# A change to a kernel

A Trainium2 kernel in Tile. Each change is traced through the code before it is run; then its result is given, and at the end why.

## The inputs

From the reference program:

~~~python
kernel_name = 'mk_conv_seq_d2_conv_nchw512_64207e'
def setup_inputs(seed: int = 0):
    np.random.seed(seed)
    _w = jnp.asarray
    def _rec_inputs():
        import jax
        import jax.numpy as jnp
        _gk = jax.random.key(seed)
        x = -0.0002928 + 1 * jax.random.normal(jax.random.fold_in(_gk, 1), (8, 512, 32, 32), jnp.float32)
        return x
    x = _rec_inputs()
    def _L0_conv_setup():
        import jax, jax.numpy as jnp
        import numpy as np
        GROUPS = 8
        N_HEADS = 8
        EPS = 1e-05
        key = jax.random.key(seed)
        ks = jax.random.split(key, 3)
        B, C, H, W = (8, 512, 32, 32)
        x = jax.random.normal(ks[0], (B, C, H, W), dtype=jnp.float32)
        qkv_w = jax.random.normal(ks[1], (3 * C, C), dtype=jnp.float32) * (1.0 / np.sqrt(C))
        proj_w = jax.random.normal(ks[2], (C, C), dtype=jnp.float32) * (1.0 / np.sqrt(C))
        return {'x': x, 'norm_gamma': jnp.ones((C,), jnp.float32), 'norm_beta': jnp.zeros((C,), jnp.float32), 'qkv_w': qkv_w, 'qkv_b': jnp.zeros((3 * C,), jnp.float32), 'proj_w': proj_w, 'proj_b': jnp.zeros((C,), jnp.float32)}
    _L0_conv_all = _L0_conv_setup()
    _L0_conv_in = {k: v for k, v in _L0_conv_all.items() if k in ('norm_gamma', 'norm_beta', 'qkv_w', 'qkv_b', 'proj_w', 'proj_b', )}
    del _L0_conv_all
    def _L1_conv_setup():
        import jax, jax.numpy as jnp
        import numpy as np
        EPS = 1e-05
        GROUPS = 8
        NUM_HEADS = 8
        def _group_norm(x, w, b):
            B, C, H, W = x.shape
            xg = x.reshape(B, GROUPS, -1)
            mean = xg.mean(axis=-1, keepdims=True)
            var = xg.var(axis=-1, keepdims=True)
            xn = ((xg - mean) * jax.lax.rsqrt(var + EPS)).reshape(B, C, H, W)
            return xn * w[None, :, None, None] + b[None, :, None, None]
        key = jax.random.key(seed)
        ks = jax.random.split(key, 6)
        C = 512
        s = 1.0 / np.sqrt(C)
        return {'x': jax.random.normal(ks[0], (8, C, 32, 32), dtype=jnp.float32), 'gn_w': jnp.ones((C,), jnp.float32), 'gn_b': jnp.zeros((C,), jnp.float32), 'wq': jax.random.normal(ks[1], (C, C), jnp.float32) * s, 'bq': jnp.zeros((C,), jnp.float32), 'wk': jax.random.normal(ks[2], (C, C), jnp.float32) * s, 'bk': jnp.zeros((C,), jnp.float32), 'wv': jax.random.normal(ks[3], (C, C), jnp.float32) * s, 'bv': jnp.zeros((C,), jnp.float32), 'wp': jax.random.normal(ks[4], (C, C), jnp.float32) * s, 'bp': jnp.zeros((C,), jnp.float32)}
    _L1_conv_all = _L1_conv_setup()
    _L1_conv_in = {k: v for k, v in _L1_conv_all.items() if k in ('gn_w', 'gn_b', 'wq', 'bq', 'wk', 'bk', 'wv', 'bv', 'wp', 'bp', )}
    del _L1_conv_all
    return {
        "x": x,
        "L0_conv_norm_gamma": _L0_conv_in["norm_gamma"],
        "L0_conv_norm_beta": _L0_conv_in["norm_beta"],
        "L0_conv_qkv_w": _L0_conv_in["qkv_w"],
        "L0_conv_qkv_b": _L0_conv_in["qkv_b"],
        "L0_conv_proj_w": _L0_conv_in["proj_w"],
        "L0_conv_proj_b": _L0_conv_in["proj_b"],
        "L1_conv_gn_w": _L1_conv_in["gn_w"],
        "L1_conv_gn_b": _L1_conv_in["gn_b"],
        "L1_conv_wq": _L1_conv_in["wq"],
        "L1_conv_bq": _L1_conv_in["bq"],
        "L1_conv_wk": _L1_conv_in["wk"],
        "L1_conv_bk": _L1_conv_in["bk"],
        "L1_conv_wv": _L1_conv_in["wv"],
        "L1_conv_bv": _L1_conv_in["bv"],
        "L1_conv_wp": _L1_conv_in["wp"],
        "L1_conv_bp": _L1_conv_in["bp"],
    }
~~~

## The kernel

This version passes the check below. Parts that the changes do not touch are left out, as marked.

~~~python
from collections import deque
from contextlib import ExitStack
import concourse.bass as bass
import concourse.tile as tile
from concourse import mybir
from concourse._compat import with_exitstack
from concourse.masks import make_identity
F32 = mybir.dt.float32
BF16 = mybir.dt.bfloat16
I32 = mybir.dt.int32
AF = mybir.ActivationFunctionType
ALU = mybir.AluOpType
# ... lines 13 to 15 left out
DRAM = bass.MemoryType.DRAM
P = 128
B, C, H, W = 8, 512, 32, 32
# ... lines 19 to 24 left out
NC = C // P
NT = S // P
HALF = S // 2
# ... lines 28 to 31 left out
LEAD = 2
RP = 32
NQ = P // RP
CH = C // 2
A11, S3, A12, A22, S1, S2, S4 = range(7)
NW = 7
K, V, Q, O = range(4)
FACTOR = {1: A11, 2: A12, 3: S4, 4: A22, 5: S1, 6: S2, 7: S3}
ORDER = (1, 5, 6, 2, 7, 3, 4)
OUTER = (1, 2, 6, 5, 7, 3, 4)
LAST_ORDER = (1, 5, 6, 7, 2, 3, 4)
QT = HALF // 2
RING = 6
# ... lines 45 to 53 stand in the diff
        at = layer * NVEC + which + cc
        return self.vec_sb[:, at : at + 1]
def make_constants(nc, const, env, vecs):
    env.vec_sb = const.tile([P, 2 * NVEC], F32, name="vec_sb")
# ... lines 58 to 61 left out
    for g in range(P // gsize):
        sl = slice(g * gsize, (g + 1) * gsize)
# ... lines 64 to 70 left out
):
    nc = tc.nc
    xpool = ctx.enter_context(tc.tile_pool(name="xpool", bufs=2))
    acts = ctx.enter_context(tc.tile_pool(name="acts", bufs=1))
    epool = ctx.enter_context(tc.tile_pool(name="epool", bufs=PARTS + RING))
    apool = ctx.enter_context(tc.tile_pool(name="apool", bufs=2))
    small = ctx.enter_context(tc.tile_pool(name="small", bufs=2))
    dram = ctx.enter_context(tc.tile_pool(name="dram", bufs=2, space=DRAM))
    wdram = ctx.enter_context(tc.tile_pool(name="wdram", bufs=1, space=DRAM))
    ps, turns = {}, [0]
    out_bias = acts.tile([P, 2, NC], F32, name="out_bias")
    out_step = acts.tile([P, 2, 2], F32, name="out_step")
    bias_step = acts.tile([P, 2, 2, 2], F32, name="bias_step")
    lmax = acts.tile([RP, 2, RP], F32, name="lmax")
    nc.gpsimd.memset(lmax, 1.0)
    rmax = acts.tile([RP, 2, RP], F32, name="rmax")
    nc.gpsimd.memset(rmax, 1.0)
    jobs = [(b0 + i, layer) for b0 in range(0, B, 2) for layer in range(2) for i in range(2)]
    xs = {}
    todo = []
    clock = [0.0]
    def later(delay, fn):
        todo.append((clock[0] + delay, fn))
    def advance(us):
        clock[0] += us
        due = sorted((t for t in todo if t[0] <= clock[0]), key=lambda t: t[0])
        for t in due:
            todo.remove(t)
            t[1]()
    def banks(half, use):
        if half in ps:
            ps.pop(half)[0].__exit__(None, None, None)
        turns[0] += 1
        guard = tc.tile_pool(
            name=f"ps{half}_{turns[0]}", bufs=2 if use == "two" else 1, space=PSUM,
            side=("left", "right")[half], reuse_waits="tile",
        )
        ps[half] = (guard, guard.__enter__())
# ... lines 109 to 112 left out
    def raw_block(layer, which, i, j):
        if which == O:
            w, at = wp[layer], 0
        else:
            w, at = wqkv[layer], {Q: 0, K: C, V: 2 * C}[which]
        cols = slice(at + i * CH, at + (i + 1) * CH)
        return w[j * CH : (j + 1) * CH, cols].rearrange("(cc p) o -> p cc o", p=P)
    factors, deep, begins = {}, {}, []
    def load_blocks(w, layer, which):
        for i in range(2):
            for j in range(2):
                nc.sync.dma_start(w[:, 2 * j + i], raw_block(layer, which, i, j))
    def factor(w, part):
        if part == 0:
            nc.vector.tensor_add(w[:, S1], w[:, S3], w[:, A22])
        elif part == 1:
            nc.vector.tensor_sub(w[:, S2], w[:, S1], w[:, A11])
        elif part == 2:
            nc.vector.tensor_sub(w[:, S3], w[:, A11], w[:, S3])
        else:
# ... lines 133 to 143 stand in the diff
        if not plan or len(held) == RING:
            return
        key = plan.popleft()
        n, which, o = key
        layer = jobs[n][1]
        w = epool.tile([P, NW, P], F32, tag="e", name=f"w_{which}_{n}_{o}")
        held[key] = w
        if (which, layer, o) in deep:
            nc.sync.dma_start(w, deep[which, layer, o])
        else:
            if o in BLOCK:
                src = raw_block(layer, which, *BLOCK[o])
            else:
                src = factors[which, layer][:, FACTOR[o]]
            nc.sync.dma_start(wide(w), src)
            if which != V:
                raw.add(key)
    def prepare(key):
# ... lines 162 to 164 left out
        n, which, o = key
        w = held[key]
        for part in range(4):
            factor(w, part)
# ... lines 169 to 191 stand in the diff
    def wide(w):
        return w.rearrange("p a b -> p (a b)")[:, : 2 * CH].rearrange("p (cc o) -> p cc o", cc=2)
    def x_tile(b):
        xs[b] = xpool.tile([P, NC, S], F32, tag="x", name=f"x_{b}")
        return xs[b]
    def load_x(b):
        for cc in range(NC):
            nc.sync.dma_start(xs[b][:, cc, :], x[b, cc * P : (cc + 1) * P, :])
    class Norm:
        def __init__(self, n):
            b, layer = jobs[n]
# ... lines 203 to 229 left out
        def sums_alone(self, cc):
            off, mv = self.off[:, cc : cc + 1], self.mv[:, cc, :]
            def first():
# ... lines 233 to 235 left out
            return first, lambda: nc.vector.tensor_scalar(mv, mv, 1.0 / S, None, ALU.mult)
# ... lines 237 to 244 left out
        def groups(self):
# ... lines 246 to 257 left out
            for h in range(2):
                src = dg[h * NC : (h + 1) * NC].rearrange("c k -> (c k)").unsqueeze(0)
# ... lines 260 to 263 left out
        def factors(self, chunks):
# ... lines 265 to 269 left out
        def apply(self, cc, cols=slice(0, S), scalar=True):
            to_, x, one = xn[0][:, cc, cols], xs[self.b][:, cc, cols], slice(cc, cc + 1)
# ... lines 272 to 279 left out
        def by_products(self, c, half, tag):
            dev = small.tile([P, 1], F32, tag="dev", name=f"dev_{c}", bufs=2)
            one = slice(c, c + 1)
            mean, mul, off = self.mr[:, one, 0], self.mul[:, one], self.off[:, one]
            box = []
# ... lines 285 to 306 left out
    def norm_steps(n):
# ... lines 308 to 310 left out
        def factors():
# ... lines 312 to 322 left out
        steps = [norm.groups, factors] + [lambda cc=cc: norm.apply(cc) for cc in range(NC)]
# ... lines 324 to 384 left out
    def half_phase(n, which, group, order):
        steps = []
        begins.clear()
        for i in range(2):
            by = {b: bank(i, b, f"{b}_{which}_{n}_{i}") for b in ("zyuv", "uvzy")[i]}
            product, put5, put, begin = group(i)
# ... lines 391 to 394 left out
        for o in order:
            key = (n, which, o)
            turns = (1, 0) if o == order[-1] and n > 0 else (0, 1)
            def first(o=o, i=turns[0]):
# ... lines 399 to 407 left out
    def v_phase(n, order, first=None):
        vt[0] = acts.tile([P, NT, C], F32, tag="v", name=f"v_{n}")
        dst, src = vt[0], xn[0]
        def group(i):
            s5 = epool.tile([P, 2, HALF], F32, tag="e", name=f"s5_{n}_{i}")[:, 0, :]
            begun = []
            def one(o, ps, ti, cc, start):
# ... lines 415 to 432 left out
            def put(oh, sh, ps):
                t0 = sh * NT // 2 + 2 * i
                to_ = dst[:, t0 : t0 + 2, oh * CH : (oh + 1) * CH]
                if sh == 0:
                    nc.scalar.copy(to_, tokens(ps))
                else:
                    nc.vector.tensor_add(to_, tokens(ps), tokens(s5))
            return product, lambda ps: nc.scalar.copy(s5, ps), put, begin
        return half_phase(n, V, group, order)
    def sums_of_four(r, slots):
        def blk(a, b):
            return r[:, a, b * QT : (b + 1) * QT]
        def first():
# ... lines 446 to 450 left out
        return first, second
    class OutputSums:
        def __init__(self, n):
            self.n, self.src, self.at = n, qt[0], {}
        def steps(self, c):
            def first():
# ... lines 457 to 460 left out
                elif c == 3:
                    slots = []
                    for i in range(2):
                        t = apool.tile([P, HALF], F32, tag="px", name=f"os_{n}_{c}_{i}")
# ... lines 465 to 473 left out
                self.pair = sums_of_four(right(self.src, to[0], OUTER[c]), slots)
                self.pair[0]()
            return [first, lambda: self.pair[1]()]
    def deep_phases(n, extra, outs=None, early=()):
        dst = {}
        with_v = n >= DEEP_V
        kinds = ((V,) if with_v else ()) + ((O,) if outs else ()) + (K, Q)
        chains = [(which, o) for which in kinds for o in (OUTER_V if which == V else OUTER)]
# ... lines 482 to 488 stand in the diff
                if key in holds:
                    holds[key] -= 1
                    if holds[key] == 0:
                        del holds[key]
        def p_tile(key, name, uses):
            while len(holds) >= PARTS:
                assert values or outer
                next_work(len(chains), True)
            holds[key] = uses
            return epool.tile([P, 2, HALF], F32, tag="e", name=name)
        def spend(us):
# ... lines 500 to 516 stand in the diff
            elif extra and extra[0][0] <= c - base and room > 0.65:
                us, fn = 0.65, extra.popleft()[1]
            else:
                return False
            fn()
            spend(us)
            return True
        def pump(c, limit):
            while free_at[0] < clock[0] + AHEAD and next_work(c, limit=limit):
                pass
# ... lines 527 to 534 stand in the diff
                (0.0, 20.0, 2, 0.7, c2[1]), (0.0, 21.5, 3, 0.75, c3[0]), (0.0, 22.5, 3, 0.7, c3[1]),
                (0.0, 25.5, 4, 1.14, combined[1]), (0.0, 27.5, 4, 0.75, c4[0]),
                (0.0, 28.5, 4, 0.7, c4[1]), (27.0, 30.5, 5, 0.75, c5[0]), (27.0, 31.5, 5, 0.7, c5[1]),
                (0.0, 33.0, 6, 1.14, combined[2]), (31.0, 34.5, 6, 0.75, c6[0]),
                (31.0, 35.5, 6, 0.7, c6[1]),
            ):
                planned.append((since, by, for_, us, fn))
        def job(which):
            return n - 1 if which == O else n
        fives = {}
        def quarter(which, oh, sh):
            if which == V:
                return vt[0][:, 4 * sh : 4 * sh + 4, oh * CH : (oh + 1) * CH]
            return dst[which][:, 2 * oh : 2 * oh + 2, sh * HALF : (sh + 1) * HALF]
        def begin(c):
            which, o = chains[c]
            m = job(which)
            b, layer = jobs[m]
            if o == OUTER[0] and which in (K, Q):
                name = "k" if which == K else "q"
                dst[which] = acts.tile([P, NC, S], F32, tag=name, name=f"{name}_{n}")
                (kt if which == K else qt)[0] = dst[which]
            if c + 2 < len(chains):
                ahead, oo = chains[c + 2]
                prepare((job(ahead), ahead, oo))
            if which == O and not with_v and c in (3, 4):
                soon.extend(outs.steps(c + 2))
            if which == O:
                while any(for_ <= c - base for _, _, for_, _, _ in planned):
                    planned.popleft()[-1]()
            if which == V and c == 1:
                vt[0] = acts.tile([P, NT, C], F32, tag="v", name=f"v_{n}")
            if which == O or o not in PLACE:
                uses = {1: 2, 6: 2, 5: 2, 7: 2}.get(o, 1) if which == O else 2 if o == 1 else 1
                e = p_tile((which, o), f"p_{n}_{c}", uses)
                if which == V:
                    e = e.rearrange("p a (b c) -> p (a b) c", b=2)
            else:
                e = quarter(which, *PLACE[o])
            tiles[which, o] = e
            s5 = small.tile([P, QT], F32, tag="s5", name=f"s5_{n}_{c}", bufs=3)
            fives[which, o] = s5
            half = (c + len(chains)) % 2
            ends = c + 1 == len(chains)
            names = "yvzu" if ends else ("vyuz", "zyuv")[(c // 2) % 2]
            z, y, u, w = (bank(half, b, f"{b}d_{n}_{c}")[:, :QT] for b in names)
            if which == O:
                r = right(outs.src, to[0], o)
# ... lines 583 to 595 left out
            def bias(oo):
# ... lines 597 to 599 left out
                if which == O:
# ... lines 601 to 604 left out
                if o == 3:
                    return bias_step[:, layer, int(which == Q), oo : oo + 1]
                return env.vec(layer, BK if which == K else BQ, oc)
            def product(i, ps, start):
                if which == V:
                    for ti in range(2):
                        tokens = slice(ti * P, (ti + 1) * P)
                        nc.tensor.matmul(
                            ps[:, tokens], moving[i][:, tokens], lhs[:, FACTOR[i], :],
# ... lines 614 to 616 left out
                nc.tensor.matmul(
                    ps, lhs[:, FACTOR[i], :], moving[i], start=start, stop=True,
                    skip_group_check=True,
                )
            def put(oo, ph, ps):
                if which == V:
                    nc.scalar.copy(
                        e[:, 2 * ph : 2 * ph + 2, oo * P : (oo + 1) * P],
                        ps.rearrange("p (t c) -> p t c", t=2),
                    )
                    return
                to_ = e[:, oo, ph * QT : (ph + 1) * QT]
                b = bias(oo)
                if ph == 0:
                    if b is None:
                        nc.scalar.copy(to_, ps)
                    else:
                        nc.scalar.activation(to_, ps, AF.Identity, bias=b)
                elif ends and oo == 1:
                    nc.scalar.activation(to_, ps, AF.Identity, bias=b)
                    nc.vector.tensor_add(to_, to_, s5)
                elif b is None:
                    nc.vector.tensor_add(to_, ps, s5)
                else:
                    nc.vector.scalar_tensor_tensor(to_, ps, b, s5, ALU.add, ALU.add)
            return chain(product, lambda ps: nc.scalar.copy(s5, ps), put, z, y, u, w)
        def end(c):
            which, o = chains[c]
            m = job(which)
            used((m, which, o))
            def p(k):
                return tiles[which, k]
            def add(to_, a, b, frees):
# ... lines 650 to 655 stand in the diff
                    to_ = p(o)[:, 2:4, :].rearrange("p t (o c) -> p t o c", o=2)
                    five = fives[V, o].rearrange("p (t c) -> p t c", t=2).unsqueeze(2)
                    nc.vector.tensor_add(to_, to_, five.to_broadcast([P, 2, 2, P]))
                def plus(to_, a):
# ... lines 660 to 670 stand in the diff
                    4: ((7, 4),),
                }.get(o, ()):
                    plus(*step)
                return
            if which == O:
                b, layer = jobs[m]
                xt = xs[b]
                def more(oh, sh, part, moved=False):
                    cols = slice(sh * HALF, (sh + 1) * HALF)
                    to_ = xt[:, 2 * oh : 2 * oh + 2, cols]
                    def go():
                        if moved:
                            nc.gpsimd.dma_start(to_, p(part), accum_op=ALU.add)
                        else:
                            nc.vector.tensor_add(to_, to_, p(part))
                        let_go((which, part))
                        parts[oh, sh] -= 1
                        waiting[oh, sh] -= 1
                        if layer == 1 and parts[oh, sh] == 0:
                            rows = slice(oh * CH, (oh + 1) * CH)
                            later(8.0 if moved else 2.0, lambda: nc.sync.dma_start(
# ... lines 692 to 697 stand in the diff
                        go()
                    else:
                        outer.append(go)
                        free.append(go)
                if o == 1:
                    more(0, 0, 1, m > 0)
                elif o == 2:
                    more(0, 0, 2, True)
                elif o == 6:
                    add(p(6), p(6), p(1), 1)
                    more(0, 1, 6)
                elif o == 5:
                    more(0, 1, 5)
                    more(1, 1, 5, m in (0, 2))
                elif o == 7:
# ... lines 713 to 715 left out
                elif o == 3:
                    more(0, 1, 3, True)
                elif o == 4:
# ... lines 719 to 722 left out
            }.get(o, ()):
                add(p(to_), p(to_), p(a), a)
        live, parts = {}, {(0, 0): 2, (0, 1): 3, (1, 1): 2, (1, 0): 2}
        waiting, free = dict.fromkeys(parts, 0), []
        soon, outer = deque(early), deque()
        def thunk(i, c, j):
            def go():
                if with_v and not began:
                    began.append(clock[0])
                    free_at[0] = clock[0] + TAIL
# ... lines 733 to 736 left out
                if with_v:
                    if chains[c][0] != V and order[j] in (7, 3):
                        spend(0.38)
                    pump(c, limits[i] and clock[0] + limits[i])
                elif order[j] in (7, 3):
                    if soon:
                        soon.popleft()()
                    elif outer:
                        outer.popleft()()
                        while outer and outer[0] in free:
                            outer.popleft()()
                    elif extra and extra[0][0] <= c:
                        extra.popleft()[1]()
                if j == 6:
                    end(c)
                    if c + 1 == len(chains):
                        while outer:
                            outer.popleft()()
                        assert not values and not planned
                advance(takes(c))
            return go
        def takes(c):
            return 0.446 if chains[c][0] == V else 0.432
        for which, o in chains[:2]:
            prepare((job(which), which, o))
        at = sorted((7 * c + 2 * j, c, j) for c in range(len(chains)) for j in range(7))
        at = [(c, j) for _, c, j in at]
        c = len(chains) - 1
        at[-10:] = [
            (c, 0), (c - 1, 4), (c, 1), (c, 2), (c - 1, 5), (c - 1, 6), (c, 3), (c, 4), (c, 5), (c, 6)
# ... lines 767 to 773 stand in the diff
            limits.append(limit)
            if chains[c][0] != V and (LAST_ORDER if c + 1 == len(chains) else ORDER)[j] == 7:
                limit = takes(c) + SLACK
            if limit is not None:
                limit += takes(c)
        limits.reverse()
        return [thunk(i, c, j) for i, (c, j) in enumerate(at)], plan_sums
    def last_weights(n):
        w = acts.tile([P, NW, 2, CH], F32, tag="deep", name="w_last")
        nc.sync.dma_start(w, factors[O, jobs[n][1]])
        return w
    def last_right(sh, o):
        at = slice(sh * QT, (sh + 1) * QT)
# ... lines 787 to 791 left out
    def last_sums(sh):
        def start():
            if sh == 0:
                tx[0] = acts.tile([P, 3, 2, HALF], F32, tag="t", name="t_last")
            nc.vector.tensor_sub(last_right(sh, 5), last_right(sh, 7), last_right(sh, 1))
# ... lines 797 to 803 left out
    def last_proj(n, w, sh):
        b, layer = jobs[n]
        xt = xs[b]
        by = {t: bank(sh, t, f"{t}_last_{sh}") for t in ("zyuv", "uvzy")[sh]}
        z, y, u, w5 = (by[t] for t in "zyuv")
        def product(o, ps, start):
            r = last_right(sh, o)
            for oc in range(2):
                for cc in range(2):
                    nc.tensor.matmul(
                        ps[:, oc * QT : (oc + 1) * QT],
                        w[:, FACTOR[o], cc, oc * P : (oc + 1) * P], r[:, cc, :],
# ... lines 816 to 826 left out
        def put(oh, ph, ps):
            to_ = quarter(oh, ph)
            for a in range(2):
                oc = 2 * oh + a
                nc.vector.scalar_tensor_tensor(
                    to_[:, a], chunks(ps)[:, a], out_bias[:, layer, oc : oc + 1], to_[:, a],
                    ALU.add, ALU.add,
                )
                nc.sync.dma_start(
                    out[b, oc * P : (oc + 1) * P, sh * HALF + ph * QT : sh * HALF + (ph + 1) * QT],
                    to_[:, a],
                )
# ... lines 839 to 842 left out
    class Attention:
# ... lines 844 to 852 left out
        def scores(self, i, tag="sc"):
            n, q, k = self.n, self.q, self.k
            groups, steps, es = self.groups, self.steps, self.es
# ... lines 856 to 871 left out
        def add(self, i):
            g, kc = self.steps[i]
            first = 2 * self.pairs(g)
# ... lines 875 to 893 left out
        def values(self, i):
            n, v = self.n, self.v
            groups, steps, es, po = self.groups, self.steps, self.es, self.po
# ... lines 897 to 915 left out
        def take(self, g, middle=None):
            n, q = self.n, self.q
            hp, sh = self.groups[g]
            to_ = q[:, hp, sh * HALF : (sh + 1) * HALF]
            p = self.po.pop(g)
            px = apool.tile([P, HALF], F32, tag="px", name=f"px_{n}_{g}")
            nc.scalar.copy(px, p[:, 0, :])
            if middle is None:
                nc.vector.tensor_add(to_, p[:, 1, :], px)
                return
            middle()
            py = apool.tile([P, HALF], F32, tag="px", name=f"py_{n}_{g}")
            nc.scalar.copy(py, p[:, 1, :])
            nc.vector.tensor_add(to_, py, px)
        def reduce(self, g):
# ... lines 931 to 934 left out
            nc.vector.tensor_reduce(
                self.r[:, 0, m, :], self.acc.pop(g).rearrange("p j (b e) -> p (j b) e", e=RP), AX.X,
# ... lines 937 to 940 left out
            before = self.groups[g - 1]
# ... lines 942 to 945 left out
            r, first = self.r, slice(0, RP)
            ends = g + 1 == len(self.groups)
            lt = small.tile([RP, 2, RP], F32, tag="lt", name=f"lt_{n}_{g}", bufs=1)
            ri = small.tile([P, 2, 2, RP // 2], F32, tag="ri", name=f"ri_{n}_{g}", bufs=1)
            box = []
            def gather():
                for i in range(1, NQ):
                    src, to_ = r[i * RP : (i + 1) * RP, 0], r[first, i]
                    if ends:
                        nc.vector.tensor_copy(to_, src)
                    else:
                        nc.sync.dma_start(to_, src)
            def invert():
                inv = ri[first].rearrange("p m j b -> p m (j b)")
                nc.vector.tensor_reduce(lt, r[first].rearrange("p a m b -> p m b a"), AX.X, ALU.add)
                nc.vector.reciprocal(inv, lt)
                box.append(apool.tile([P, 2, HALF], F32, tag="rb", name=f"rb_{n}_{g}", bufs=1))
                if ends:
                    for i in range(1, NQ):
                        nc.vector.tensor_copy(
                            ri[i * RP : (i + 1) * RP, :, 0, :], ri[first, :, i * RP // HD, :]
                        )
                else:
# ... lines 969 to 973 left out
                    for j in range(2):
                        nc.sync.dma_start(
                            box[0][j * HD : (j + 1) * HD],
# ... lines 977 to 980 left out
            def spread():
                if ends:
                    nc.vector.transpose(
                        box[0].rearrange("p m (b e) -> p m b e", e=RP),
                        ri[:, :, 0, :].unsqueeze(3).to_broadcast([P, 2, RP // 2, RP]),
# ... lines 986 to 995 stand in the diff
            self.values(0)
            if 2 in chores:
                chores[2]()
# ... lines 999 to 1006 stand in the diff
                    self.add_pair(i - LEAD)
# ... lines 1008 to 1016 stand in the diff
                if i in chores:
                    chores[i]()
                advance(1.71)
# ... lines 1020 to 1030 left out
    def sums(n):
        def start():
            tx[0] = acts.tile([P, 3, 2, HALF], F32, tag="t", name=f"t_{n}")
            combine(xn[0], tx[0], 0)
        return [start] + [lambda part=part: combine(xn[0], tx[0], part) for part in (1, 2, 3)]
    def out_combines(n, outs):
        def start():
            to[0] = acts.tile([P, 4, 2, HALF], F32, tag="k", name=f"to_{n}")
            combine(outs.src, to[0], 0)
        def part(i):
            return lambda: combine(outs.src, to[0], i)
        return start, [part(i) for i in (1, 2, 3)]
    def out_sums(n, outs):
        start, parts = out_combines(n, outs)
        c0, c1, c2, c3, c4 = (outs.steps(c) for c in range(5))
        steps = c0 + [start] + c3 + c1 + [parts[0]] + c2 + [parts[1]] + c4 + [parts[2]]
        times = (0.1, 1.0, 2.5, 4.5, 5.5, 6.5, 7.5, 8.6, 14.0, 15.8, 16.5, 17.5, 19.2, 21.0)
        for at, step in zip(times, steps):
            later(at, step)
    def deep_steps(n):
        made = []
        def sums_(part, direct):
            if not made:
                made.append(True)
                d = acts.tile([P, 4, 7, QT], F32, tag="deep", name=f"deep_{n}")
                deep_x[0], deep_t[0] = d[:, :, :4, :], d[:, :, 4:, :]
            inner_sums(part, direct)
        return [
            lambda part=part, direct=direct: sums_(part, direct)
            for direct in (True, False) for part in range(4)
        ]
    def extend_plan(n):
        plan.extend((n, V, o) for o in (OUTER_V if n >= DEEP_V else ORDER))
        plan.extend((n - 1, O, o) for o in (OUTER if n >= DEEP_V else ORDER))
        plan.extend((n, which, o) for which in (K, Q) for o in OUTER)
    def make_out_bias(layer):
        rows, bvb = [], []
        def load():
            bvb.append(apool.tile([P, C], F32, tag="px", name=f"bvb_{layer}"))
            nc.sync.dma_start(bvb[0], bv[layer : layer + 1, :].to_broadcast([P, C]))
            for i in range(2):
                rows.append(apool.tile([P, 2, HALF], F32, tag="acc", name=f"rows_{layer}_{i}"))
                nc.sync.dma_start(
                    rows[i],
                    wrows[layer][i * CH : (i + 1) * CH].rearrange("(oc p) c -> p oc c", p=P),
                )
        def add_up(oc):
            r = rows[oc // 2][:, oc % 2, :]
            nc.vector.scalar_tensor_tensor(
                r, r, 1.0, bvb[0], ALU.mult, ALU.mult,
                accum_out=out_bias[:, layer, oc : oc + 1],
            )
            if oc == NC - 1:
                a0 = layer * NVEC + BP
                nc.vector.tensor_add(
                    out_bias[:, layer, :], out_bias[:, layer, :], env.vec_sb[:, a0 : a0 + NC]
                )
                nc.vector.tensor_sub(
# ... lines 1089 to 1109 stand in the diff
    def idle_products(half, tag, name, cols=HALF):
        nc.tensor.matmul(
            bank(half, tag, name)[:, :cols], env.blk,
            env.blk.unsqueeze(1).to_broadcast([P, HALF // P, P])[:, : cols // P],
# ... lines 1114 to 1122 left out
    def load_chunk(cc):
        for sh in range(2):
            cols = slice(sh * HALF, (sh + 1) * HALF)
            nc.sync.dma_start(xs[0][:, cc, cols], x[0, cc * P : (cc + 1) * P, cols])
    def load_block(w, which, i, j):
        nc.sync.dma_start(w[:, 2 * j + i], raw_block(0, which, i, j))
    v0 = acts.tile([P, NW, 2, CH], F32, tag="q", name="raw_v0")
    k0 = acts.tile([P, NW, 2, CH], F32, tag="k", name="raw_k0")
    q0 = x_tile(1).rearrange("p a s -> p (a s)")[:, : NW * 2 * CH].rearrange(
        "p (w c o) -> p w c o", w=NW, c=2
# ... lines 1133 to 1136 left out
    load_block(v0, V, 0, 0)
    load_chunk(2)
    load_chunk(3)
    for i, j in ((1, 0), (1, 1), (0, 1)):
        load_block(v0, V, i, j)
    load_blocks(k0, 0, K)
    load_blocks(q0, 0, Q)
    norm = Norm(0)
    xn[0] = acts.tile([P, NC, S], F32, tag="xn", name="xn_0")
    tx[0] = acts.tile([P, 3, 2, HALF], F32, tag="t", name="t_0")
    first = v_phase(0, (1, 5, 2, 6, 7, 3, 4), v0)
    quarter1, quarter2 = slice(0, QT), slice(QT, HALF)
    left, right_ = slice(0, HALF), slice(HALF, S)
# ... lines 1150 to 1155 left out
        for _ in range(2):
# ... lines 1157 to 1218 left out
    first[4]()
    combine(xn[0], tx[0], 1)
    factor(k0, 0)
    factor(v0, 2)
    first[5]()
    combine(xn[0], tx[0], 2)
    for part in (1, 2, 3):
        factor(k0, part)
    factor(v0, 3)
    combine(xn[0], tx[0], 3)
    store_factors(k0, 0, K)
    for layer in range(2):
        for i, which in enumerate((BK, BQ)):
# ... lines 1232 to 1236 left out
    def first_plan():
        plan.extend((0, which, o) for which in (K, Q) for o in OUTER)
        for _ in range(RING):
            fetch()
    for i, step in enumerate(deep_steps(0)):
        later(0.2 + 1.7 * i if i < 4 else 5.2 + 1.7 * i, step)
    later(5.0, first_plan)
    later(21.0, lambda: store_factors(v0, 0, V))
    for thunk in first[6:-1]:
        thunk()
    advance(0.0)
    rest = first[-1:]
    extra = deque((0, lambda part=part: factor(q0, part)) for part in range(4))
    extra.append((1, lambda: store_factors(q0, 0, Q)))
    load, bias_steps = make_out_bias(0)
    extra.append((6, load))
    extra.extend((9, fn) for fn in bias_steps)
    reads, steps = norm_steps(1)
    for n in range(-1, len(jobs)):
        last = n + 1 == len(jobs)
        outs = None
        if n >= 0:
            chores = {}
            def put(i, fn):
                while i in chores:
                    i += 1
                chores[i] = fn
            if last:
                w = last_weights(n)
# ... lines 1266 to 1277 stand in the diff
                if n == 0:
                    for i, fn in zip((3, 3, 4, 5, 6, 8, 10, 11, 12, 13, 15), reads):
                        put(i, fn)
                    at = (22, 30, 34, 35, 37, 38, 41, 44, 47, 50)
                elif n >= DEEP_V:
                    for i, fn in enumerate(reads):
                        put(3 + i, fn)
                    at = (18, 25, 26, 28, 30, 31, 33, 35, 37, 39)
                elif n + 1 == DEEP_V:
                    at = (10, 19, 22, 24, 26, 28, 30, 32, 35, 38)
                for i, fn in zip(at, steps + sums(n + 1)):
# ... lines 1289 to 1295 stand in the diff
                        put(at, fn)
                def begin_plan():
                    extend_plan(n + 1)
# ... lines 1299 to 1327 stand in the diff
                att.scores(0)
                att.scores(1)
                banks(1, "two")
                att.scores(2, "po")
                continue
            att.run(chores)
            banks(0, "one")
            banks(1, "one")
            if last:
                for i, fn in enumerate(last_sums(1)):
                    later(7.0 + 0.8 * i, fn)
                later(13.0, judge)
# ... lines 1340 to 1344 left out
            first = v_phase(n + 1, ORDER)
            for thunk in first[:-1]:
                thunk()
            rest = first[-1:]
# ... lines 1349 to 1358 stand in the diff
                    extra.extend((15, fn) for fn in reads)
        both, _ = deep_phases(n + 1, extra, outs, deep_first[:4] if outs else ())
        both[0]()
        rest[0]()
        if n < 0:
            later(22.0, lambda: load_x(1))
        for thunk in both[1:]:
            thunk()
        banks(0, "two")
        att = Attention(n + 1)
        att.scores(0)
        att.scores(1)
        banks(1, "two")
        att.scores(2, "po")
    for half in (1, 0):
        ps.pop(half)[0].__exit__(None, None, None)
# ... lines 1375 to 1378 left out
):
# ... lines 1380 to 1383 left out
    xpool = ctx.enter_context(tc.tile_pool(name="gx", bufs=1))
    acts = ctx.enter_context(tc.tile_pool(name="gacts", bufs=1))
    ppool = ctx.enter_context(tc.tile_pool(name="gp", bufs=4))
    ptpool = ctx.enter_context(tc.tile_pool(name="gpt", bufs=2))
    small = ctx.enter_context(tc.tile_pool(name="gsmall", bufs=2))
# ... lines 1389 to 1403 left out
        for cc in range(NC):
# ... lines 1405 to 1424 left out
        for cc in range(NC):
# ... lines 1426 to 1524 left out
        for layer in range(2):
# ... lines 1526 to 1552 left out
def kernel(**inputs):
# ... lines 1554 to 1557 left out
    c0, c1 = "L0_conv_", "L1_conv_"
# ... lines 1559 to 1597 left out
~~~

## The check

Each version is built for the chip and then run in the instruction-level simulator with its race detector on. The run must end, and the outputs must be finite and agree with the reference within bounds. A version can fail by a data race, a semaphore race, a deadlock, NaN or inf, wrong values, a read of memory that it has not written, or a refusal by the build. The simulator fills memory that was never written with NaN and refuses most reads of bytes that still belong to an earlier tile. Tile gives a tile its slot at its first write; tiles of one tag take their slots in the order in which the code first writes them, while other ready work may be reordered; a deadlock over slots is found when the kernel is built.

## Change 1, to the kernel above

~~~diff
--- before.py
+++ after.py
@@ -45,9 +45,10 @@
 PARTS = 6
 LANDING = 5
 BLOCK = {1: (0, 0), 2: (0, 1), 4: (1, 1)}
-AHEAD, TAIL, SLACK = 0.8, 12.0, 1.3
+AHEAD, TAIL, SLACK, BEHIND = 0.8, 12.0, 1.3, 1.2
 PLACE = {2: (0, 0), 6: (0, 1), 5: (1, 1), 7: (1, 0)}
-DEEP_V = 3
+DEEP_V = 2
+ROUNDS = {0: ((O, 0), (K, 1)), 1: ((V, 1), (Q, 1)), 2: ((O, 1),), 3: ((V, 0),)}
 OUTER_V = (1, 6, 7, 2, 3, 5, 4)
 class Env:
     def vec(self, layer, which, cc):
@@ -133,11 +134,8 @@
             nc.vector.tensor_sub(w[:, S4], w[:, A12], w[:, S2])
     def store_factors(w, layer, which):
         keep = wdram.tile([P, NW, 2, CH], F32, name=f"keep_{which}_{layer}")
-        if (which, layer) == (O, 1):
-            nc.sync.dma_start(keep, w)
-        else:
-            for s in (slice(S1, NW), slice(S3, S3 + 1)):
-                nc.sync.dma_start(keep[:, s], w[:, s])
+        for s in (slice(S1, NW), slice(S3, S3 + 1)):
+            nc.sync.dma_start(keep[:, s], w[:, s])
         factors[which, layer] = keep
     plan, held, raw = deque(), {}, set()
     def fetch():
@@ -169,23 +167,36 @@
         keep = wdram.tile([P, NW, P], F32, name=f"deep_{which}_{jobs[n][1]}_{o}")
         deep[which, jobs[n][1], o] = keep
         later(1.0, lambda: nc.sync.dma_start(keep, w))
-    def deep_values(layer):
-        box = {}
-        def load(o):
-            w = epool.tile([P, NW, P], F32, tag="e", name=f"w_values_{layer}_{o}")
-            box[o] = w
-            src = (
-                raw_block(layer, V, *BLOCK[o]) if o in BLOCK else factors[V, layer][:, FACTOR[o]]
-            )
-            nc.sync.dma_start(wide(w), src)
-        def make(o):
-            w = box.pop(o)
-            for part in range(4):
-                factor(w, part)
-            keep = wdram.tile([P, NW, P], F32, name=f"deep_{V}_{layer}_{o}")
-            deep[V, layer, o] = keep
-            later(1.0, lambda: nc.sync.dma_start(keep, w))
-        return load, make
+    def deep_round(which, layer):
+        box = []
+        def start():
+            t = acts.tile([P, NW, NW, P], F32, tag="deep", name=f"round_{which}_{layer}")
+            box.append(t)
+            for i in range(2):
+                for j in range(2):
+                    nc.sync.dma_start(
+                        t[:, 2 * j + i, 0:4, :].rearrange("p (cc h) o -> p cc (h o)", cc=2),
+                        raw_block(layer, which, i, j),
+                    )
+        def outer_(part):
+            factor(box[0][:, :, 0:4, :], part)
+            if part == 3 and (which, layer) == (O, 1):
+                keep = wdram.tile([P, NW, 2, CH], F32, name=f"keep_{which}_{layer}")
+                nc.sync.dma_start(
+                    keep.rearrange("p f c o -> p f (c o)"),
+                    box[0][:, :, 0:4, :].rearrange("p f a o -> p f (a o)"),
+                )
+                factors[which, layer] = keep
+        def inner(part):
+            factor(box[0].rearrange("p f a o -> p a f o"), part)
+        def store():
+            keep = wdram.tile([P, NW, NW, P], F32, name=f"deep_{which}_{layer}")
+            nc.sync.dma_start(keep, box[0])
+            for o in OUTER:
+                deep[which, layer, o] = keep[:, FACTOR[o]]
+        steps = [lambda part=part: outer_(part) for part in range(4)]
+        steps += [lambda part=part: inner(part) for part in range(4)]
+        return [start] + steps + [store]
     def used(key):
         del held[key]
         later(2.5, fetch)
@@ -482,7 +493,7 @@
         base = len(OUTER) if with_v else 0
         tiles = {}
         values, planned = deque(), deque()
-        began, free_at = [], [0.0]
+        began, free_at, ready = [], [0.0], {}
         holds = {}
         def let_go(*keys):
             for key in keys:
@@ -500,17 +511,20 @@
             free_at[0] = max(free_at[0], clock[0]) + us
         def next_work(c, forced=False, limit=None):
             now = clock[0] - began[0] if began else 0.0
-            room = 9.9 if limit is None else limit - max(free_at[0], clock[0])
+            start = max(free_at[0], clock[0])
+            room = 9.9 if limit is None else limit - start
+            if forced:
+                start = 1e9
             if planned and planned[0][1] <= now and not forced:
                 _, _, _, us, fn = planned.popleft()
             elif values:
-                if values[0][0] > room:
+                if values[0][0] > room or ready[values[0][1]] > start:
                     return False
                 us, fn = values.popleft()
             elif planned and planned[0][0] <= now and not forced:
                 _, _, _, us, fn = planned.popleft()
             elif outer:
-                if room < 1.22 and outer[0] not in free:
+                if outer[0] not in free and (room < 1.22 or ready.get(outer[0], 0.0) > start):
                     return False
                 fn = outer.popleft()
                 us = 0.0 if fn in free else 1.22
@@ -527,8 +541,8 @@
         def plan_sums():
             start, combined = out_combines(n - 1, outs)
             c0, c1, c2, c3, c4, c5, c6 = (outs.steps(c) for c in range(7))
-            later(0.1, c0[0])
-            later(1.0, c0[1])
+            later(4.4, c0[0])
+            later(5.0, c0[1])
             for since, by, for_, us, fn in (
                 (0.0, 13.5, 2, 1.14, start), (0.0, 15.0, 1, 0.75, c1[0]), (0.0, 16.0, 1, 0.7, c1[1]),
                 (0.0, 17.5, 2, 1.14, combined[0]), (0.0, 19.0, 2, 0.75, c2[0]),
@@ -650,6 +664,7 @@
                 def go():
                     nc.vector.tensor_add(to_, a, b)
                     let_go((which, frees))
+                ready[go] = clock[0] + BEHIND
                 outer.append(go)
             if which == V:
                 def add_five():
@@ -660,11 +675,13 @@
                     def go():
                         nc.vector.tensor_add(p(to_), p(to_), p(a))
                         let_go((V, a))
+                    ready[go] = clock[0] + BEHIND
                     values.append((1.22, go))
                 if c < 2:
                     add_five()
                     spend(0.72)
                 else:
+                    ready[add_five] = clock[0] + BEHIND
                     values.append((0.72, add_five))
                 for step in {
                     6: ((6, 1),), 7: ((7, 6),), 2: ((2, 1),), 3: ((6, 3),), 5: ((6, 5), (5, 7)),
@@ -692,6 +709,7 @@
                                 out[b, rows, cols].rearrange("(c p) s -> p c s", p=P), to_
                             ))
                     waiting[oh, sh] += 1
+                    ready[go] = clock[0] + BEHIND
                     if not moved:
                         outer.append(go)
                     elif waiting[oh, sh] == 1:
@@ -767,7 +785,7 @@
         ]
         if with_v:
             at[:11] = [
-                (0, 0), (0, 1), (0, 2), (0, 3), (0, 4), (1, 0), (0, 5), (1, 1), (0, 6), (1, 2), (1, 3)
+                (0, 0), (0, 1), (1, 0), (0, 2), (1, 1), (0, 3), (1, 2), (0, 4), (0, 5), (1, 3), (0, 6)
             ]
         limits, limit = [], None
         for c, j in reversed(at):
@@ -986,10 +1004,10 @@
                     )
             def normalise():
                 nc.vector.tensor_mul(place, place, box[0])
-            times = (0.0, 0.2, 2.0, 4.0) if ends else (0.0, 7.6, 7.7, 16.2)
+            times = (0.0, 0.2, 4.2, 5.5) if ends else (0.0, 7.6, 7.7, 16.2)
             for at, step in zip(times, (gather, invert, spread, normalise)):
                 later(at, step)
-        def run(self, chores, between=None, middle=None):
+        def run(self, chores, taken=False):
             steps = self.steps
             self.add(1)
             self.add(2)
@@ -999,8 +1017,6 @@
             for i in range(3, len(steps) + LEAD):
                 if i < len(steps):
                     self.scores(i)
-                if i - LEAD == len(steps) - 1 and between:
-                    between()
                 self.values(i - LEAD)
                 g, kc = steps[i - LEAD]
                 if kc % 2 == 1 and kc < 2 * self.pairs(g):
@@ -1008,9 +1024,8 @@
                 if i in self.due:
                     self.due.pop(i)()
                 if kc == NT - 1:
-                    if middle and g + 1 == len(self.groups):
+                    if taken and g + 1 == len(self.groups):
                         self.reduce(g)
-                        self.take(g, middle)
                     else:
                         self.finish(g)
                     advance(0.85)
@@ -1089,21 +1104,6 @@
                     out_step[:, layer, :], out_bias[:, layer, 0:2], out_bias[:, layer, 2:4]
                 )
         return load, [lambda oc=oc: add_up(oc) for oc in range(NC)]
-    def first_factors(put, which_layers):
-        box = []
-        def start():
-            box.append(acts.tile([P, 2, NW, 2, CH], F32, tag="deep", name=f"raw_{len(factors)}"))
-            for i, (which, layer) in enumerate(which_layers):
-                load_blocks(box[0][:, i], layer, which)
-        put(2, start)
-        at = 9
-        for i, (which, layer) in enumerate(which_layers):
-            for part in range(4):
-                at += 3
-                put(at, lambda i=i, part=part: factor(box[0][:, i], part))
-            put(at + 1, lambda i=i, which=which, layer=layer: store_factors(
-                box[0][:, i], layer, which
-            ))
     deep_x, deep_t = [None], [None]
     banks(0, "one")
     banks(1, "one")
@@ -1266,12 +1266,12 @@
                 for i, fn in enumerate(last_sums(0)):
                     put(49 + 3 * i, fn)
             else:
-                if n == 0:
-                    first_factors(put, [(O, 0), (V, 1)])
-                elif n == 1:
-                    first_factors(put, [(K, 1), (Q, 1)])
-                elif n == 2:
-                    first_factors(put, [(O, 1)])
+                for at, made in zip((2, 25), ROUNDS.get(n, ())):
+                    first, *made, store = deep_round(*made)
+                    put(at, first)
+                    for i, fn in enumerate(made):
+                        put(at + 4 + i, fn)
+                    put(at + 12, store)
                 for i, (_, fn) in enumerate(extra):
                     put(2 + i, fn)
                 at = (10, 19, 22, 24, 26, 28, 36, 39, 42, 45)
@@ -1289,7 +1289,8 @@
                     put(i, fn)
                 deep_first = deep_steps(n + 1)
                 if n + 1 >= DEEP_V:
-                    for at, fn in zip((41, 43, 45, 47, 49, 51, 53, 55), deep_first):
+                    late = (49, 50, 51, 53, 54, 55, 57, 58)
+                    for at, fn in zip(late if n == 1 else (41, 43, 45, 47, 49, 51, 53, 55), deep_first):
                         put(at, fn)
                 else:
                     for at, fn in zip((52, 54, 57, 59), deep_first[4:]):
@@ -1299,29 +1300,26 @@
                     for _ in range(RING):
                         fetch()
                 put(61 if n + 1 < DEEP_V else 56, begin_plan)
-                if DEEP_V - 1 <= n <= DEEP_V:
-                    load, make = deep_values(jobs[n + 1][1])
-                    for i, o in enumerate(OUTER_V):
-                        put(23 + 4 * i, lambda o=o: load(o))
-                        put(29 + 4 * i, lambda o=o: make(o))
             assert max(chores, default=0) < NT * len(att.groups)
             if n + 1 >= DEEP_V and not last:
                 outs = OutputSums(n)
                 ahead = deque()
                 if jobs[n][1] == 1 and jobs[n][0] + 2 < B:
                     ahead.append((11, lambda b=jobs[n][0] + 2: (x_tile(b), load_x(b))))
+                if n == 1:
+                    load, bias_steps = make_out_bias(1)
+                    ahead.append((8, load))
+                    ahead.extend((11, fn) for fn in bias_steps)
                 both, plan_sums = deep_phases(n + 1, ahead, outs)
-                def between():
-                    banks(0, "one")
-                    both[0]()
-                    both[1]()
-                att.run(chores, between, both[2])
+                att.run(chores, True)
                 extra = ahead
                 plan_sums()
-                banks(1, "one")
+                banks(0, "one")
                 if n + 2 < len(jobs):
                     reads, steps = norm_steps(n + 2)
-                for thunk in both[3:]:
+                att.take(len(att.groups) - 1, both[0])
+                banks(1, "one")
+                for thunk in both[1:]:
                     thunk()
                 banks(0, "two")
                 att = Attention(n + 1)
@@ -1349,10 +1347,6 @@
             extra = deque()
             if jobs[n][1] == 1 and jobs[n][0] + 2 < B:
                 extra.append((11, lambda b=jobs[n][0] + 2: (x_tile(b), load_x(b))))
-            if n == 1:
-                load, bias_steps = make_out_bias(1)
-                extra.append((8, load))
-                extra.extend((11, fn) for fn in bias_steps)
             if n + 2 < len(jobs):
                 reads, steps = norm_steps(n + 2)
                 if n + 2 <= DEEP_V:
~~~

### Trace

1. The diff, in order.
   - Constants: `BEHIND` is new, `DEEP_V` goes from 3 to 2, and `ROUNDS` is new.
   - `store_factors` loses its (O, 1) arm.
   - `deep_values` becomes `deep_round`: an SBUF tile `[P, 7, 7, 128]` with tag "deep", and DRAM tiles `keep_…` and `deep_…`.
   - `next_work` gains `ready` times. `plan_sums` moves c0 to 4.4 and 5.0.
   - `at[:11]` is reordered, and the calls `banks(0, "one")` and `banks(1, "one")` move.
   - `ends` times become 4.2 and 5.5. `run` loses `between`/`middle`, and the last `take` moves after `run`.
   - `first_factors` is replaced by chores from `ROUNDS`; the `late` slots are new; `make_out_bias(1)` moves to the deep branch.

2. Space of tag "deep". The new tile takes 7·7·128·4 = 25088 bytes. `deep_{n}` takes 4·7·256·4 = 28672 bytes under the same tag, so the slot does not grow.

3. Are the factor layouts right? `start` writes raw block (i, j) to `t[:, 2 * j + i, 0:4, :]`. The slots are A11=0, S3=1 (raw A21), A12=2 and A22=3, as in `load_blocks`. Inside a block, (cc h) gives a = 2cc+h, where cc is the contraction chunk and h the output half. `wide(w)` puts cc and o at the same offsets, since 256 columns are two slots of 128. `outer_` fills f = 4, 5, 6 and rewrites 1 for a = 0..3. `inner` then fills a = 4, 5, 6 and rewrites 1 for every f. Every byte of the 49 blocks is written before `store`. `keep[:, FACTOR[o]]` is `[P, 7, 128]`, the shape of `w` in `fetch`. The layout holds.

4. Operands of the round. The DMA destination is `[P, 2, 256]`, and h and o merge because they adjoin. VectorE adds run over `[P, 4, 128]` and `[P, 7, 128]` in SBUF, which is legal. The outer factors of (O, 1) go to `keep_3_1` after part 3 and before `inner`. Slots 0:4 viewed as 512 columns match `[P, NW, 2, CH]`, which `last_weights` reads. `inner(2)` overwrites a = 1 (S3) later, and Tile orders that write behind the DMA's read.

5. Does each weight exist before its fetch?
   - Job 1's plan is laid at n=0, chore 61. It needs V of layer 0 undivided (`deep` has no (V, 0) yet, and `factors[V, 0]` exists) and O of layer 0, stored at chore 14.
   - Job 2 is planned at n=1, chore 56. V1 is stored at 14, Q1 at 37, and K1 at 37 of n=0.
   - Job 3 needs O of job 2, layer 1 (planned at n=2, chore 56, round (O, 1) stored at 14).
   - Job 4 needs V0, made at n=3.
   
   These keys skip `raw.add`, and they need no further factoring. No reader of `factors[O, 0]` or `factors[V, 1]` remains in the printed lines, since `deep` is tested first.

6. Chore order. Rounds are placed first: 2, 6..13, 14, 25, 29..36, 37. At n=0 the eleven reads land at 3, 4, 5, 15..22. The steps then land at 23, 38, 39, 40, 41, 42, 43, 44, 47, 50, still in order. At n=1, if the reads leave few extras, the steps go to 15, 19, 22, 24, 26, 28, 38, 39, 40, 41. The deep sums start at 49, and `begin_plan` finds 56 free between 55 and 57. At n=2, with no extras left, the reads end at 20 and the steps start at 21. The maximum stays below 64. The second round tile starts at 25, after the first one's store at 14.

7. Does the loop's rebinding of `first`, `made` and `at` harm anything? `deep_round(*made)` is evaluated before assignment, `at` is set again before use, and `first` is set again by `v_phase`. Nothing is lost.

8. Last group: can `normalise` be emitted before `take` has written its rows of q? Set the clock to 0 at `reduce`. `advance(0.85)` and `advance(1.71)` bring it to 2.56. `take` copies px, then `both[0]` advances 0.446 to about 3.01. py is then copied and `tensor_add` emitted. `normalise` is due at 5.5 and `spread` at 4.2, so both follow `take`.

9. Does c0 read q before normalisation? `plan_sums` runs at 2.56, so c0 is due at 6.96 and 7.56, after 5.5. Planned `start` has since = 0.0, but `free_at[0] = clock[0] + TAIL` holds `pump` back for 11.2 µs. Forced work skips planned entries. Chain O begins at c = 7, past 20 µs, so c0 is ready.

10. PSUM. `banks(0, "one")` comes before `take`. Could the last po live in half 0? The passing code also changed half 0 before `values` of the last step wrote po, so po must be in half 1. `both[0]` is (0, 0), half (0+28)%2 = 0. `both[1]` is (0, 1), also half 0. `both[2]` is (1, 0), half 1, after `banks(1, "one")`. The new `at[:11]` holds (0,0..6) and (1,0..3) exactly once each, with j rising per chain.

11. New V tile: `vt[0]` is made at `begin(1)`, now the third thunk, after all `values` reads of the old v. c = 0 (o = 1) goes to a p tile, so it does not need it.

12. `ready` lookups. Every entry appended to `values` gets a `ready` value, so no KeyError arises. `forced` sets `start = 1e9`, so `p_tile` cannot loop on an unready head. The queue order of adds is kept.

13. `make_out_bias(1)` in phase 2 takes one px slot and both acc slots. The px users of `OutputSums` are forced out by c - base = 6, and load waits for 8. A hazard would be the load and its bias steps left over into `run(n=2)`, where `scores(5)` wants an acc slot ahead of chore 5. The four steps may go from c - base 11 to 20, about 70 products at 0.43 µs, each costing 0.65 of booked time. Queued outer adds are finite, so they finish in the phase. Part of the limits sits in omitted lines, so this is probable rather than proved. Their first consumer is O of job 2, in phase 3.

14. Forecast. No printed line gives a fault. The riskiest new access is `normalise` on q's last rows, closed by 5.5 against about 3.01 in step 8. Leftover risk sits with the acc slots of step 13 and omitted lines. A pass is expected.

Verdict before the run: it passes the check (chance of passing: 83 in 100).

### Result

The version deadlocked.

~~~text
DeadlockException: Deadlock detected!
Tile x_2_5594 (needed by I-5595, InstDMACopy from kernel.py::210) is waiting for a slot of tag 'x' of pool 'xpool' (bufs=2); all of that tag's slots are held by x_0_106, x_1_109.
Tile round_3_1_4123 (needed by I-4124, InstDMACopy from kernel.py::177) is waiting for a slot of tag 'deep' of pool 'acts' (bufs=1); all of that tag's slots are held by deep_2_3093.
Tile bvb_1_3885 (needed by I-3886, InstDMACopy from kernel.py::1085) is waiting for a slot of tag 'px' of pool 'apool' (bufs=2); all of that tag's slots are held by os_1_3_0_3579, os_1_3_1_3580.
Tile s5_2_7_3561 (needed by I-3574, InstTensorCopy from kernel.py::656) is waiting for a slot of tag 's5' of pool 'small' (bufs=3); all of that tag's slots are held by s5_2_4_3462, s5_2_5_3491, s5_2_6_3528.
If the tiles on a line above must be live at the same time, raise bufs= for their tag or give some of them another tag.
  line 1584, in kernel: with tile.TileContext(nc) as tc:
~~~

## Trying a fix

The first blockage is `s5_2_7`: I-3574, `nc.scalar.copy(s5, ps)` of job 2's first O chain, finds its three slots held by the V chains' `s5_2_4` to `s5_2_6`. Each is freed by its `add_five`, queued in `values`. The change starts `both[0]` after `run`, so the 2.56 µs of `advance` after it are gone, yet `TAIL` still blocks 12 µs. By the printed costs, overdue `planned` steps and `plus(2,1)` precede `add_five` for `s5_2_4`, which then follows chain 7's vector `put` of `s5_2_7`. VectorE waits for the copy, and the copy for VectorE. The lines for `bvb_1` (px), `round_3_1` (deep) and `x_2` (x) are likely later victims. This repair emits a slot's last reader before its next tile's consumer; forcing it in `begin` holds whatever the clock.

~~~diff
--- before.py
+++ after.py
@@ -494,5 +494,5 @@
         tiles = {}
         values, planned = deque(), deque()
-        began, free_at, ready = [], [0.0], {}
+        began, free_at, ready, owed = [], [0.0], {}, set()
         holds = {}
         def let_go(*keys):
@@ -587,4 +587,6 @@
                 e = quarter(which, *PLACE[o])
             tiles[which, o] = e
+            while which != V and chains[c - 3] in owed:
+                next_work(c, True)
             s5 = small.tile([P, QT], F32, tag="s5", name=f"s5_{n}_{c}", bufs=3)
             fives[which, o] = s5
@@ -672,4 +674,5 @@
                     five = fives[V, o].rearrange("p (t c) -> p t c", t=2).unsqueeze(2)
                     nc.vector.tensor_add(to_, to_, five.to_broadcast([P, 2, 2, P]))
+                    owed.discard((V, o))
                 def plus(to_, a):
                     def go():
@@ -683,4 +686,5 @@
                 else:
                     ready[add_five] = clock[0] + BEHIND
+                    owed.add((V, o))
                     values.append((0.72, add_five))
                 for step in {
~~~

Before chains 7, 8 and 9 take an `s5` tile, the additions of chains 4, 5 and 6 are now emitted; those chains have ended by then. Forced work keeps the queue order and skips `planned`, whose steps `begin` still places before their products. No tile or byte is added. The remaining risk is a fault hidden behind this one, chiefly `make_out_bias(1)` holding both acc slots if its last steps spill into the next attention. A pass is more likely than not. Chance of passing: 77 in 100.

The patched version passed the check.

The run confirms that tying slot reuse to the queued addition ends the deadlock, and that the acc slots hold; the patched version was not run on a chip. The patch cures the fault. For the forced entries it gives up the `ready` and `room` checks, and `plus` entries ahead in `values` go out early too. The place of chain 7's vector `put` lies in the left-out body of `chain`; that it came before that addition is inferred from the message and the pass. Chain 7 stands in job 2's phase, but `job(which)` makes it an O chain of job 1.

## Why change 1 failed

A slot is handed on only when the last reader of its old tile has run. So that reader must not stand, in VectorE's order, behind work that needs the next tile. The rule follows from the message and the stated slot rules, with VectorE's order kept as written by `tc.manual_schedule`.

Before the change `DEEP_V` was 3: the deep phase of job 2 had no V chains, and from job 3 on only the clock kept this order. By estimate, at the last `pump` before chain 7's first vector `put`, the old clock stood 2.56 µs later, which likely outweighed the planned sums that fell due meanwhile.

On a chip. The build stops while the instructions are being ordered, so no program exists and nothing reaches a chip.

The trace in hindsight. No step visited tag `s5`. Step 12 came nearest: "The queue order of adds is kept." It checked `KeyError` and `p_tile`, but not how far an `add_five` may lag behind `bufs=3`. Step 11 looked only at the new `v` tile.

Step 9 put the hold on `pump` at 11.2 µs. With the two `spend(0.72)` calls it is about 12.64. It also stopped there, without adding the queued work up against chain 7. Steps 8 and 10 worked with `both[0]` after `run`, but asked only about `normalise` and PSUM, not about the queued additions. `bufs=3`, `values.append((0.72, add_five))`, the `planned` times and the `at` list were all printed. So step 14 was wrong to forecast a pass and to leave the leftover risk with the `acc` slots and omitted lines alone.

Step 13 feared the `acc` slots. The patched version leaves `make_out_bias` and its place in `ahead` unchanged and passes, so they were no independent fault.

To carry over. When a change moves or delays deferred readers paced by an emission clock, count for each rotating tag how many tiles are written before the oldest one's last reader is traced, and compare that with `bufs`. A larger count is a deadlock where the tag's other slots stay held too and that reader stands behind work that waits for the new tile, be it in its engine's fixed order, as under `tc.manual_schedule`, or because it depends on that work's data. A margin that comes only from the clock must be recomputed.
